# Two transformer layers: attention, top-two expert feed-forward, and an MLP

A Trainium2 kernel in raw Bass, and a series of changes to it. Each change is traced through the code, then its result is given.

The kernel runs two layers over 1024 tokens of 384 channels, with one hand-written program per engine ordered only by named semaphores. SP moves data: weights in, the split high and low halves of queries and keys from the two-slot buffer `stage` into `q_stack` and `k_stack`, the negated row maxima from `shift` into row 96 of `q_stack`, and the result out. The tensor engine does transposes, projections, scores, value sums and expert matmuls into the eight PSUM banks; the scalar engine does square roots, exponentials, GELU and the high halves; the vector engine does statistics, rotary embedding, low halves, maxima, gating and residual sums. The Pool engine fills constants, builds the bias tables `key_of` and `bias_of`, and adds the output bias. Attention buffers and feed-forward buffers share memory, and counts such as `l0proj_add` and `ff_add` separate the phases.

## The inputs

The reference program's inputs, by name, type and shape:

~~~text
x: float32 [1, 32, 32, 384]
L0_conv_qkv_w: float32 [1152, 384]
L0_conv_qkv_b: float32 [1152]
L0_conv_proj_w: float32 [384, 384]
L0_conv_proj_b: float32 [384]
L0_ffn_gate_w: float32 [8, 384]
L0_ffn_gate_b: float32 [8]
L0_ffn_w_fc: float32 [8, 1536, 384]
L0_ffn_b_fc: float32 [8, 1536]
L0_ffn_w_proj: float32 [8, 384, 1536]
L0_ffn_b_proj: float32 [8, 384]
L1_conv_wq: float32 [384, 384]
L1_conv_bq: float32 [384]
L1_conv_wk: float32 [384, 384]
L1_conv_bk: float32 [384]
L1_conv_wv: float32 [384, 384]
L1_conv_bv: float32 [384]
L1_conv_wo: float32 [384, 384]
L1_conv_bo: float32 [384]
L1_conv_attn_biases: float32 [12, 2]
L1_conv_ln1_g: float32 [384]
L1_conv_ln1_b: float32 [384]
L1_conv_ln3_g: float32 [384]
L1_conv_ln3_b: float32 [384]
L1_conv_w1: float32 [384, 1536]
L1_conv_b1: float32 [1536]
L1_conv_w2: float32 [1536, 384]
L1_conv_b2: float32 [384]
L1_ffn_gate_w: float32 [384, 6]
L1_ffn_gate_b: float32 [6]
L1_ffn_w1: float32 [6, 384, 1536]
L1_ffn_b1: float32 [6, 1536]
L1_ffn_w2: float32 [6, 1536, 384]
L1_ffn_b2: float32 [6, 384]
~~~

## The kernel

This version passes the check below.

~~~python
from contextlib import ExitStack
import numpy as np
import concourse.bass as bass
from concourse import mybir
F32 = mybir.dt.float32
F32R = mybir.dt.float32r
BF16 = mybir.dt.bfloat16
U32 = mybir.dt.uint32
ALU = mybir.AluOpType
ACT = mybir.ActivationFunctionType
AX = mybir.AxisListType
P = 128
T = 1024
C = 384
F = 1536
NT = T // P
NC_ = C // P
NF = F // P
H = 12
D = C // H
HPC = P // D
SCALE = float(D) ** -0.5
HALF = 512
NH = T // HALF
S = 64
ROPE = 8
E0, E1 = 8, 6
QUARTER = 256
NQ = T // QUARTER
ROW_MAX = 96
P_RING = 3
LEAD = 14
NEG = 2
def build(nc, a, out):
    with ExitStack() as ctx:
        program(nc, a, out, ctx)
def maxima_order():
    order = []
    for h in range(H):
        for t in range(NT):
            order.append(("tile", h, t))
            if h and t == NEG - 1:
                order.append(("turn", h - 1, 0))
    order.append(("turn", H - 1, 0))
    return order
def program(nc, a, out, ctx):
    def sb(name, shape, dt=F32, where=ctx):
        return where.enter_context(nc.sbuf_tensor(name, shape, dt))
    def sem(name):
        return ctx.enter_context(nc.semaphore(name))
    LN_PE = {0: 0, 1: NT, 3: 2 * NT, 4: 3 * NT, 5: 4 * NT}
    XN = {k: NT * k for k in range(6)}
    x_res = sb("x_res", [P, NT, C])
    flat = sb("flat", [P, NT, C])
    xT = sb("xT", [P, NC_, T])
    xn = sb("xn", [P, 2, C])
    ident = sb("ident", [P, P])
    bn_raw = sb("bn_raw", [P, NT, 6])
    bn_mv = sb("bn_mv", [P, NT, 2])
    var_eps = sb("var_eps", [P, NT])
    std = sb("std", [P, NT])
    rstd0 = sb("rstd0", [P, NT])
    newton = sb("newton", [P, NT])
    rstd = sb("rstd", [P, NT])
    affine = sb("affine", [P, 2, 2, NC_])
    attT = xT
    with ExitStack() as att:
        q_stack = sb("q_stack", [P, H, T], F32R, att)
        k_stack = sb("k_stack", [P, H, T], F32R, att)
        v_tok = sb("v_tok", [P, NT, C], F32, att)
        w_qkv = sb("w_qkv", [P, NC_, 3 * C], F32, att)
        w_o = sb("w_o", [P, NC_, C], F32, att)
        b_qkv = sb("b_qkv", [P, 3 * C], F32, att)
        b_o = sb("b_o", [P, C], F32, att)
        ones_v = sb("ones_v", [P, D], F32, att)
        neg_max = sb("neg_max", [P, H, NT], F32, att)
        row_max = sb("row_max", [P, H, NT], F32, att)
        variate = sb("variate", [P, 12, H], F32, att)
        key_of = sb("key_of", [P, P], BF16, att)
        bias_of = sb("bias_of", [P, H, P], BF16, att)
        trig = sb("trig", [P, 2, NT, ROPE], F32, att)
        shift = sb("shift", [NT, 2, P], F32R, att)
        with ExitStack() as early:
            stage = sb("stage", [P, 2, 4, NC_, QUARTER], F32R, early)
            qk_tok = sb("qk_tok", [P, 2 * C], F32, early)
            rot = sb("rot", [P, 4, H, ROPE], F32, early)
        probs = sb("probs", [P, P_RING, T], F32, att)
        rden = sb("rden", [D, NH, HALF], F32, att)
    with ExitStack() as ff:
        w1 = [sb(f"w1_{i}", [P, NC_, F], F32, ff) for i in range(2)]
        w2 = [sb(f"w2_{i}", [P, NF, C], F32, ff) for i in range(2)]
        hT = sb("hT", [P, 2, NF, HALF], F32, ff)
        b1 = sb("b1", [P, 15, NF], F32, ff)
        b2 = sb("b2", [8, C], F32, ff)
        w_gate = sb("w_gate", [P, NC_, 8], F32, ff)
        b_gate = sb("b_gate", [P, 8], F32, ff)
        scores = sb("scores", [P, NT, 8], F32, ff)
        top = sb("top", [P, NT, 8], F32, ff)
        top_i = sb("top_i", [P, NT, 8], U32, ff)
        top_f = sb("top_f", [P, NT, 2], F32, ff)
        lanes = sb("lanes", [P, 8], F32, ff)
        gates = sb("gates", [P, 4, NT], F32, ff)
        comb = sb("comb", [P, NT, 8], F32, ff)
        comb2 = sb("comb2", [P, NT, 8], F32, ff)
        combT = sb("combT", [8, T], F32, ff)
        ones_row = sb("ones_row", [1, P], F32, ff)
    bank = ctx.enter_context(nc.psum_tensor("bank", [P, 8, HALF], F32))
    G = {}
    def named(name):
        if name not in G:
            G[name] = sem(name)
        return G[name]
    loads = {}
    block = ctx.enter_context(nc.Block())
    @block.sync
    def _(sp):
        def load(name, dst, src):
            sp.dma_start(dst, src).then_inc(named(name), 16)
            loads[name] = loads.get(name, 0) + 16
        def attention_weights(n, pre):
            load(f"{pre}w", w_qkv[:, :, :], a[f"{pre}qkv"].rearrange("(c p) n -> p c n", p=P))
            load(f"{pre}w", b_qkv[:, :], a[f"{pre}bqkv"].partition_broadcast(P))
            load(f"{pre}w2", w_o[:, :, :], a[f"{pre}wo"].rearrange("(c p) n -> p c n", p=P))
            load(f"{pre}w2", b_o[:, :], a[f"{pre}bo"].partition_broadcast(P))
        def stacks(n, pre):
            for qr in range(NQ):
                done = named(f"{pre}stack{qr % 2}")
                sp.wait_ge(named(f"{pre}lo"), 2 * (qr + 1))
                tok = slice(qr * QUARTER, (qr + 1) * QUARTER)
                for j in range(HPC):
                    for stack, rows, kind in ((q_stack, 0, 0), (q_stack, 1, 1), (q_stack, 2, 0),
                                              (k_stack, 0, 2), (k_stack, 1, 2), (k_stack, 2, 3)):
                        sp.dma_start(stack[D * rows:D * rows + D, j:H:HPC, tok].bitcast(F32),
                                     stage[D * j:D * j + D, qr % 2, kind, :, :].bitcast(F32)).then_inc(done, 16)
            for h in range(H):
                sp.wait_ge(named(f"{pre}shift"), h + 1)
                sp.dma_start(q_stack[ROW_MAX:ROW_MAX + 1, h, :].rearrange("p (t q) -> p t q", t=NT).bitcast(F32),
                             shift[:, h % 2, :].bitcast(F32)).then_inc(named(f"{pre}shifted{h % 2}"), 16)
        def expert_weights(u, w1_src, w2_src):
            if u >= 2:
                sp.wait_ge(named("ff_y"), NT * (u - 1))
            load(f"ffw{u % 2}", w1[u % 2][:, :, :], w1_src.rearrange("(c p) n -> p c n", p=P))
            load(f"ffw{u % 2}", w2[u % 2][:, :, :], w2_src.rearrange("(c p) n -> p c n", p=P))
        for half in range(2):
            load("x_in", x_res[:, 4 * half:4 * half + 4, :],
                 a["x"][half * HALF:half * HALF + HALF, :].rearrange("(t p) c -> p t c", p=P))
        load("const", affine[:, :, :, :], a["affine"])
        attention_weights(0, "l0")
        stacks(0, "l0")
        sp.wait_ge(named("l0proj_add"), NT)
        load("ffc", b1[:, :, :], a["b1"])
        load("ffc", b2[:, :], a["l0b2"])
        load("ffc", w_gate[:, :, :], a["l0gate_w"].rearrange("(c p) n -> p c n", p=P))
        load("ffc", b_gate[:, :], a["l0gate_b"].partition_broadcast(P))
        for e in range(E0):
            expert_weights(e, a["l0w1"][e], a["l0w2"][e])
        sp.wait_ge(named("ff_add"), NT * E0)
        attention_weights(1, "l1")
        load("l1trig", trig[:, :, :, :], a["trig"])
        load("l1bias", variate[:, 0:2, :], a["attn_biases"].partition_broadcast(P))
        stacks(1, "l1")
        sp.wait_ge(named("l1proj_add"), NT)
        load("ffc", b1[:, :, :], a["b1"])
        load("ffc", b2[0:1, :], a["mlp_b2"])
        expert_weights(E0, a["mlp_w1"], a["mlp_w2"])
        expert_weights(E0 + 1, a["l1w1"][0], a["l1w2"][0])
        sp.wait_ge(named("ff_add"), NT * (E0 + 1))
        load("ffc", b2[0:E1, :], a["l1b2"])
        load("ffc", w_gate[:, :, 0:E1], a["l1gate_w"].rearrange("(c p) n -> p c n", p=P))
        load("ffc", b_gate[:, 0:E1], a["l1gate_b"].partition_broadcast(P))
        for e in range(1, E1):
            expert_weights(E0 + 1 + e, a["l1w1"][e], a["l1w2"][e])
        for t in range(NT):
            sp.wait_ge(named("ff_add"), NT * (E0 + E1) + t + 1)
            sp.dma_start(out[t * P:(t + 1) * P, :], x_res[:, t, :]).then_inc(named("stored"), 16)
        sp.wait_ge(named("stored"), 16 * NT)
    FFC = [64, 96, 144]
    def variate_tables(pool):
        done = named("vt")
        n = [0]
        def step(ins):
            n[0] += 1
            ins.then_inc(done, 1)
            pool.wait_ge(done, n[0])
        pool.wait_ge(named("l1bias"), 16)
        diff, p1, p2, p3 = (variate[:, i, :] for i in (2, 3, 4, 5))
        r1, r2 = (variate[:, i, :] for i in (6, 7))
        step(pool.tensor_tensor(diff, variate[:, 0, :], variate[:, 1, :], ALU.subtract))
        step(pool.tensor_scalar(diff, diff, float(D) ** 0.5, 0.0, ALU.mult, ALU.add))
        pieces = bias_of[:, 0, 0:3 * H].rearrange("p (i h) -> p i h", i=3)
        step(pool.tensor_copy(pieces[:, 0, :], diff))
        step(pool.tensor_copy(p1, pieces[:, 0, :]))
        step(pool.tensor_tensor(r1, diff, p1, ALU.subtract))
        step(pool.tensor_copy(pieces[:, 1, :], r1))
        step(pool.tensor_copy(p2, pieces[:, 1, :]))
        step(pool.tensor_tensor(r2, r1, p2, ALU.subtract))
        step(pool.tensor_copy(pieces[:, 2, :], r2))
        step(pool.tensor_copy(p3, pieces[:, 2, :]))
        own = variate[:, 8, :]
        for i, piece in ((9, p1), (10, p2), (11, p3)):
            lo = 2 * (i - 9)
            step(pool.affine_select(out=variate[:, i, :], in_=piece, compare_op=ALU.is_ge, fill=0.0, base=-lo,
                                    pattern=[[0, H]], channel_multiplier=1))
            step(pool.affine_select(out=variate[:, i, :], in_=variate[:, i, :], compare_op=ALU.is_ge, fill=0.0,
                                    base=lo + 1, pattern=[[0, H]], channel_multiplier=-1))
        step(pool.tensor_tensor(own, variate[:, 9, :], variate[:, 10, :], ALU.add))
        step(pool.tensor_tensor(own, own, variate[:, 11, :], ALU.add))
        step(pool.memset(key_of[:, :], 0.0))
        for i in range(3):
            for v in range(2):
                step(pool.affine_select(out=key_of[:, S * v:S * v + S], in_=key_of[:, S * v:S * v + S],
                                        compare_op=ALU.not_equal, fill=1.0, base=-(2 * i + v),
                                        pattern=[[0, S]], channel_multiplier=1))
        for h in range(H):
            pool.tensor_scalar(bias_of[:, h, :], key_of[:, :], own[:, h:h + 1], None,
                               ALU.mult).then_inc(named("bias_of"), 1)
    @block.gpsimd
    def _(pool):
        pool.memset(ident[:, :], 0.0).then_inc(named("id0"), 1)
        pool.wait_ge(named("id0"), 1)
        pool.affine_select(out=ident[:, :], in_=ident[:, :], compare_op=ALU.not_equal, fill=1.0, base=0,
                           pattern=[[-1, P]], channel_multiplier=1).then_inc(named("ident"), 1)
        pool.wait_ge(named("ident"), 1)
        for n, pre in enumerate(("l0", "l1")):
            if n:
                pool.wait_ge(named("ff_add"), NT * E0)
            pool.memset(k_stack[ROW_MAX:ROW_MAX + 1, :, :].bitcast(F32), 1.0).then_inc(named("ones"), 1)
            pool.wait_ge(named("ones"), 2 * n + 1)
            pool.memset(ones_v[:, :], 1.0).then_inc(named("ones"), 1)
            if n:
                variate_tables(pool)
            pool.wait_ge(named("ones"), 2 * n + 2)
            acc = flat if n else x_res
            pool.wait_ge(named(f"{pre}w2"), 32)
            pool.wait_ge(named("xn"), NT * (4 if n else 1))
            for t in range(NT):
                pool.tensor_tensor(acc[:, t, :], acc[:, t, :], b_o[:, :], ALU.add).then_inc(named(f"{pre}bo"), 1)
            if not n:
                pool.wait_ge(named("l0proj_add"), NT)
            else:
                pool.wait_ge(named("l1proj_add"), NT)
            pool.memset(ones_row[:, :], 1.0).then_inc(named("ones_row"), 1)
            pool.iota(lanes[:, :], pattern=[[1, 8]], base=0, channel_multiplier=0,
                      allow_small_or_imprecise_dtypes=True).then_inc(named("lanes"), 1)
    @block.vector
    def _(dve):
        chain = [0]
        def step(ins):
            chain[0] += 1
            ins.then_inc(named("dve_chain"), 1)
            dve.wait_ge(named("dve_chain"), chain[0])
        def stats(src, t):
            step(dve.bn_stats(bn_raw[:, t, :], src[:, t, :]))
            dve.bn_aggr(bn_mv[:, t, :], bn_raw[:, t, :]).then_inc(named("stats"), 1)
        def normalize(k, src, eps, dst=None):
            dve.wait_ge(named("stats"), NT * (k + 1))
            dve.tensor_scalar(var_eps[:, :], bn_mv[:, :, 1], eps, None, ALU.add).then_inc(named("var"), 1)
            dve.wait_ge(named("std"), k + 1)
            step(dve.reciprocal(rstd0[:, :], std[:, :]))
            step(dve.tensor_tensor(newton[:, :], rstd0[:, :], rstd0[:, :], ALU.mult))
            step(dve.tensor_tensor(newton[:, :], newton[:, :], var_eps[:, :], ALU.mult))
            step(dve.tensor_scalar(newton[:, :], newton[:, :], -0.5, 1.5, ALU.mult, ALU.add))
            step(dve.tensor_tensor(rstd[:, :], newton[:, :], rstd0[:, :], ALU.mult))
            for t in range(NT):
                if dst is None:
                    seq = LN_PE[k] + t
                    if seq >= 2:
                        dve.wait_ge(named("ln_tr"), seq - 1)
                to = dst[:, t, :] if dst is not None else xn[:, t % 2, :]
                dve.tensor_scalar(to, src[:, t, :], bn_mv[:, t, 0:1], rstd[:, t:t + 1],
                                  ALU.subtract, ALU.mult).then_inc(named("xn"), 1)
        def qkv(n, pre):
            dve.wait_ge(named(f"{pre}w"), 32)
            if n:
                dve.wait_ge(named("l1trig"), 16)
            for t in range(NT + 1):
                if t < NT:
                    b = 3 * (t % 2)
                    dve.wait_ge(named(f"{pre}qkv_mm"), t + 1)
                    if t:
                        dve.wait_ge(named(f"{pre}qk_tr"), t)
                    for i in range(2):
                        ins = dve.tensor_tensor(qk_tok[:, C * i:C * i + C], bank[:, b + i, 0:C],
                                                b_qkv[:, C * i:C * i + C], ALU.add)
                    if n:
                        step(ins)
                        ins = rope(t)
                    ins.then_inc(named(f"{pre}qk"), 1)
                    dve.tensor_tensor(v_tok[:, t, :], bank[:, b + 2, 0:C], b_qkv[:, 2 * C:3 * C],
                                      ALU.add).then_inc(named(f"{pre}v"), 1)
                if t:
                    u = t - 1
                    dve.wait_ge(named(f"{pre}hi"), u + 1)
                    if u % 2 == 0 and u >= 4:
                        dve.wait_ge(named(f"{pre}stack{u // 2 % 2}"), 16 * 24 * (u // 4))
                    for i in range(2):
                        tok = slice(P * (u % 2), P * (u % 2) + P)
                        ins = dve.tensor_tensor(stage[:, u // 2 % 2, 2 * i + 1, :, tok],
                                                bank[:, 6 + i, 0:C].rearrange("p (c q) -> p c q", c=NC_),
                                                stage[:, u // 2 % 2, 2 * i, :, tok].bitcast(F32), ALU.subtract)
                    ins.then_inc(named(f"{pre}lo"), 1)
        def rope(t):
            cos = trig[:, 0, t, :].unsqueeze(1).to_broadcast([P, H, ROPE])
            sin = trig[:, 1, t, :].unsqueeze(1).to_broadcast([P, H, ROPE])
            for i in range(2):
                qk = qk_tok[:, C * i:C * i + C].rearrange("p (h d) -> p h d", h=H)
                x1, x2 = qk[:, :, 0:ROPE], qk[:, :, D // 2:D // 2 + ROPE]
                dve.tensor_tensor(rot[:, 0], x1, cos, ALU.mult)
                dve.tensor_tensor(rot[:, 1], x2, sin, ALU.mult)
                dve.tensor_tensor(rot[:, 2], x2, cos, ALU.mult)
                step(dve.tensor_tensor(rot[:, 3], x1, sin, ALU.mult))
                dve.tensor_tensor(x1, rot[:, 0], rot[:, 1], ALU.subtract)
                ins = dve.tensor_tensor(x2, rot[:, 2], rot[:, 3], ALU.add)
                if i == 0:
                    step(ins)
            return ins
        def attention(n, pre):
            order = maxima_order()
            at = [0]
            def maxima(count):
                for _ in range(count):
                    if at[0] == len(order):
                        return
                    kind, h, t = order[at[0]]
                    dve.wait_ge(named(f"{pre}mx_mm"), at[0] + 1)
                    pair = 2 * (at[0] % 2)
                    if kind == "tile":
                        ins = dve.tensor_reduce(row_max[:, h, t:t + 1], bank[:, pair:pair + 2, :], AX.XY, ALU.max)
                        ins.then_inc(named(f"{pre}mx_read"), 1)
                        if t == NT - 1:
                            dve.wait_ge(named(f"{pre}mx_read"), NT * (h + 1))
                            dve.tensor_scalar(neg_max[:, h, :], row_max[:, h, :], -1.0, None,
                                              ALU.mult).then_inc(named(f"{pre}neg"), 1)
                    else:
                        if h >= 2:
                            dve.wait_ge(named(f"{pre}shifted{h % 2}"), 16 * (h // 2))
                        dve.tensor_copy(shift[:, h % 2, :], bank[0:NT, pair, 0:P]).then_inc(named(f"{pre}shift"), 1)
                    at[0] += 1
            def finish(h):
                dve.wait_ge(named(f"{pre}pv"), NT * (h + 1))
                j, c = h % HPC, h // HPC
                for half in range(NH):
                    b = 6 + (h + half) % 2
                    acc = bank[64 * half:64 * half + D, b, :]
                    den = bank[64 * half + D:64 * half + 2 * D, b, :]
                    r = rden[:, half, :]
                    step(dve.reciprocal(r, den))
                    ins = dve.tensor_tensor(attT[D * j:D * j + D, c, half * HALF:half * HALF + HALF], acc, r, ALU.mult)
                    ins.then_inc(named(f"{pre}att"), 1)
            maxima(LEAD)
            for h in range(H):
                for kt in range(NT):
                    maxima(1 + (kt == 0))
                    if kt == 2 and h:
                        finish(h - 1)
            maxima(len(order))
            finish(H - 1)
        def project(n, pre, acc):
            for t in range(NT):
                dve.wait_ge(named(f"{pre}proj"), t + 1)
                dve.wait_ge(named(f"{pre}bo"), NT)
                dve.tensor_tensor(acc[:, t, :], acc[:, t, :], bank[:, t % 4, 0:C],
                                  ALU.add).then_inc(named(f"{pre}proj_add"), 1)
                dve.wait_ge(named(f"{pre}proj_add"), t + 1)
                if n:
                    step(dve.tensor_tensor(x_res[:, t, :], x_res[:, t, :], acc[:, t, :], ALU.add))
                stats(acc, t)
        def gating(k, n_e, ffc):
            dve.wait_ge(named("ffc"), ffc)
            if n_e < 8:
                step(dve.memset(scores[:, :, n_e:8], -3.0e38))
            for t in range(NT):
                dve.wait_ge(named("gate_mm"), NT * k + t + 1)
                step(dve.tensor_tensor(scores[:, t, 0:n_e], bank[:, 4 + t % 2, 0:n_e], b_gate[:, 0:n_e], ALU.add))
                step(dve.max(top[:, t, :], scores[:, t, :]))
                dve.max_index(top_i[:, t, :], top[:, t, :], scores[:, t, :]).then_inc(named("gate_top"), 1)
            dve.wait_ge(named("gate_top"), NT * (k + 1))
            dve.wait_ge(named("lanes"), k + 1)
            step(dve.tensor_copy(top_f[:, :, :], top_i[:, :, 0:2]))
            dve.tensor_tensor(gates[:, 0, :], top[:, :, 1], top[:, :, 0], ALU.subtract).then_inc(named("gap"), 1)
            dve.wait_ge(named("gap_exp"), k + 1)
            step(dve.tensor_scalar(gates[:, 2, :], gates[:, 1, :], 1.0, None, ALU.add))
            step(dve.reciprocal(gates[:, 3, :], gates[:, 2, :]))
            step(dve.tensor_tensor(gates[:, 2, :], gates[:, 1, :], gates[:, 3, :], ALU.mult))
            for t in range(NT):
                step(dve.tensor_scalar(comb2[:, t, :], lanes[:, :], top_f[:, t, 0:1], gates[:, 3, t:t + 1],
                                       ALU.is_equal, ALU.mult))
                step(dve.tensor_scalar(comb[:, t, :], lanes[:, :], top_f[:, t, 1:2], gates[:, 2, t:t + 1],
                                       ALU.is_equal, ALU.mult))
                dve.tensor_tensor(comb[:, t, :], comb[:, t, :], comb2[:, t, :], ALU.add).then_inc(named("comb"), 1)
            for t in range(NT):
                dve.wait_ge(named("comb_tr"), NT * k + t + 1)
                dve.tensor_copy(combT[:, t * P:(t + 1) * P], bank[0:8, 4 + t % 2, 0:P]).then_inc(named("combT"), 1)
            for t in range(NT):
                dve.wait_ge(named("b2_mm"), NT * k + t + 1)
                dve.tensor_tensor(x_res[:, t, :], x_res[:, t, :], bank[:, 6 + t % 2, 0:C],
                                  ALU.add).then_inc(named("b2_add"), 1)
            dve.wait_ge(named("b2_add"), NT * (k + 1))
        def feed_forward(u, expert, last):
            for t in range(NT):
                dve.wait_ge(named("ff_y"), NT * u + t + 1)
                y = bank[:, 4 + t % 2, 0:C]
                if expert is None:
                    ins = dve.tensor_tensor(x_res[:, t, :], x_res[:, t, :], y, ALU.add)
                else:
                    ins = dve.scalar_tensor_tensor(out=x_res[:, t, :], in0=y, scalar=comb[:, t, expert:expert + 1],
                                                   in1=x_res[:, t, :], op0=ALU.mult, op1=ALU.add)
                ins.then_inc(named("ff_add"), 1)
                if last:
                    dve.wait_ge(named("ff_add"), NT * u + t + 1)
                    stats(x_res, t)
            dve.wait_ge(named("ff_add"), NT * (u + 1))
        dve.wait_ge(named("x_in"), 32)
        for t in range(NT):
            stats(x_res, t)
        normalize(0, x_res, 1e-6)
        qkv(0, "l0")
        attention(0, "l0")
        project(0, "l0", x_res)
        dve.wait_ge(named("l0proj_add"), NT)
        normalize(1, x_res, 1e-5)
        gating(0, E0, FFC[0])
        for e in range(E0):
            feed_forward(e, e, e == E0 - 1)
        normalize(2, x_res, 1e-6, flat)
        dve.wait_ge(named("xn"), 3 * NT)
        for t in range(NT):
            stats(flat, t)
        normalize(3, flat, 1e-5)
        qkv(1, "l1")
        attention(1, "l1")
        project(1, "l1", flat)
        dve.wait_ge(named("l1proj_add"), NT)
        normalize(4, flat, 1e-5)
        feed_forward(E0, None, True)
        normalize(5, x_res, 1e-5)
        gating(1, E1, FFC[2])
        for e in range(E1):
            feed_forward(E0 + 1 + e, e, False)
    @block.scalar
    def _(act):
        def root(k):
            act.wait_ge(named("var"), k + 1)
            act.activation(std[:, :], var_eps[:, :], ACT.Sqrt).then_inc(named("std"), 1)
        def to_xT(k, aff=None):
            if aff is not None:
                act.wait_ge(named("const"), 16)
            for t in range(NT):
                act.wait_ge(named("ln_tr"), LN_PE[k] + t + 1)
                tok = slice(t * P, (t + 1) * P)
                if aff is None:
                    ins = act.activation(xT[:, :, tok], bank[:, t % 4, 0:C].rearrange("p (c q) -> p c q", c=NC_),
                                         ACT.Copy)
                else:
                    for c in range(NC_):
                        ins = act.activation(xT[:, c, tok], bank[:, t % 4, c * P:(c + 1) * P], ACT.Identity,
                                             scale=affine[:, aff, 0, c:c + 1], bias=affine[:, aff, 1, c:c + 1])
                ins.then_inc(named("xT"), 1)
        def high_halves(n, pre):
            for t in range(NT):
                act.wait_ge(named(f"{pre}qk_tr"), t + 1)
                if t % 2 == 0 and t >= 4:
                    act.wait_ge(named(f"{pre}stack{t // 2 % 2}"), 16 * 24 * (t // 4))
                for i in range(2):
                    ins = act.activation(stage[:, t // 2 % 2, 2 * i, :, P * (t % 2):P * (t % 2) + P],
                                         bank[:, 6 + i, 0:C].rearrange("p (c q) -> p c q", c=NC_), ACT.Copy)
                ins.then_inc(named(f"{pre}hi"), 1)
        def softmax(n, pre):
            for i in range(2):
                act.wait_ge(named(f"{pre}stack{i}"), 16 * 24 * NQ // 2)
            for u in range(H * NT):
                act.wait_ge(named(f"{pre}st"), u + 1)
                if u >= P_RING:
                    act.wait_ge(named(f"{pre}pv"), u - P_RING + 1)
                act.activation(probs[:, u % P_RING, :], bank[:, 4:6, :].rearrange("p a b -> p (a b)"), ACT.Exp,
                               scale=SCALE).then_inc(named(f"{pre}exp"), 1)
        def gelu(u, func, row, ffc):
            act.wait_ge(named("ffc"), ffc)
            for half in range(NH):
                v = NH * u + half
                if v >= 2:
                    act.wait_ge(named("ff_y"), (NT // NH) * (v - 1))
                for f in range(NF):
                    act.wait_ge(named("ff_h"), NF * v + f + 1)
                    act.activation(hT[:, v % 2, f, :], bank[:, f % 4, :], func,
                                   bias=b1[:, row, f:f + 1]).then_inc(named("ff_g"), 1)
        def gap(k):
            act.wait_ge(named("gap"), k + 1)
            act.activation(gates[:, 1, :], gates[:, 0, :], ACT.Exp).then_inc(named("gap_exp"), 1)
        root(0)
        to_xT(0)
        high_halves(0, "l0")
        softmax(0, "l0")
        root(1)
        to_xT(1)
        gap(0)
        for e in range(E0):
            gelu(e, ACT.Gelu_apprx_tanh, e, FFC[0])
        root(2)
        root(3)
        to_xT(3, 0)
        high_halves(1, "l1")
        softmax(1, "l1")
        root(4)
        to_xT(4, 1)
        gelu(E0, ACT.Gelu, 14, FFC[1])
        root(5)
        to_xT(5)
        gap(1)
        for e in range(E1):
            gelu(E0 + 1 + e, ACT.Gelu, E0 + e, FFC[2])
    @block.tensor
    def _(pe):
        def transposes(k):
            pe.wait_ge(named("ident"), 1)
            for t in range(NT):
                pe.wait_ge(named("xn"), XN[k] + t + 1)
                if t >= 4:
                    pe.wait_ge(named("xT"), LN_PE[k] + t - 3)
                for c in range(NC_):
                    ins = pe.transpose(bank[:, t % 4, c * P:(c + 1) * P], xn[:, t % 2, c * P:(c + 1) * P], ident[:, :])
                ins.then_inc(named("ln_tr"), 1)
            pe.wait_ge(named("xT"), LN_PE[k] + NT)
        def qkv(n, pre):
            pe.wait_ge(named(f"{pre}w"), 32)
            for t in range(NT + 1):
                if t < NT:
                    b = 3 * (t % 2)
                    if t >= 2:
                        pe.wait_ge(named(f"{pre}v"), t - 1)
                    for i in range(3):
                        for c in range(NC_):
                            ins = pe.matmul(bank[:, b + i, 0:C], xT[:, c, t * P:(t + 1) * P],
                                            w_qkv[:, c, C * i:C * i + C], start=(c == 0), stop=(c == NC_ - 1))
                    ins.then_inc(named(f"{pre}qkv_mm"), 1)
                if t:
                    u = t - 1
                    pe.wait_ge(named(f"{pre}qk"), u + 1)
                    if u:
                        pe.wait_ge(named(f"{pre}lo"), u)
                    for i in range(2):
                        for c in range(NC_):
                            ins = pe.transpose(bank[:, 6 + i, c * P:(c + 1) * P],
                                               qk_tok[:, C * i + c * P:C * i + c * P + P], ident[:, :])
                    ins.then_inc(named(f"{pre}qk_tr"), 1)
            pe.wait_ge(named(f"{pre}lo"), NT)
            pe.wait_ge(named(f"{pre}v"), NT)
        def attention(n, pre):
            order = maxima_order()
            at = [0]
            for i in range(2):
                pe.wait_ge(named(f"{pre}stack{i}"), 16 * 24 * NQ // 2)
            pe.wait_ge(named("ones"), 2 * (n + 1))
            if n:
                pe.wait_ge(named("bias_of"), H)
            def maxima(count):
                for _ in range(count):
                    if at[0] == len(order):
                        return
                    kind, h, t = order[at[0]]
                    if at[0] >= 2:
                        was, h2, t2 = order[at[0] - 2]
                        if was == "tile":
                            pe.wait_ge(named(f"{pre}mx_read"), NT * h2 + t2 + 1)
                        else:
                            pe.wait_ge(named(f"{pre}shift"), h2 + 1)
                    pair = 2 * (at[0] % 2)
                    tok = slice(t * P, (t + 1) * P)
                    if kind == "tile":
                        own = t // (HALF // P)
                        for half in range(NH):
                            diag = n and half == own
                            ins = pe.matmul(bank[:, pair + half, :], q_stack[0:ROW_MAX, h, tok],
                                            k_stack[0:ROW_MAX, h, half * HALF:half * HALF + HALF],
                                            start=True, stop=not diag)
                            if diag:
                                o = t * P - own * HALF
                                ins = pe.matmul(bank[:, pair + half, o:o + P], bias_of[:, h, :], key_of[:, :],
                                                start=False, stop=True)
                    else:
                        pe.wait_ge(named(f"{pre}neg"), h + 1)
                        ins = pe.transpose(bank[0:NT, pair, 0:P], neg_max[:, h, :], ident[:, :])
                    ins.then_inc(named(f"{pre}mx_mm"), 1)
                    at[0] += 1
            def values(u):
                h, kt = divmod(u, NT)
                pe.wait_ge(named(f"{pre}exp"), u + 1)
                if kt == 0 and h >= 2:
                    pe.wait_ge(named(f"{pre}att"), NH * (h - 1))
                for half in range(NH):
                    b = 6 + (h + half) % 2
                    p = probs[:, u % P_RING, half * HALF:half * HALF + HALF]
                    o = 64 * half
                    pe.matmul(bank[o:o + D, b, :], v_tok[:, kt, D * h:D * h + D], p,
                              start=(kt == 0), stop=(kt == NT - 1))
                    ins = pe.matmul(bank[o + D:o + 2 * D, b, :], ones_v[:, :], p,
                                    start=(kt == 0), stop=(kt == NT - 1))
                ins.then_inc(named(f"{pre}pv"), 1)
            maxima(LEAD)
            for u in range(H * NT):
                h, kt = divmod(u, NT)
                if kt == 0:
                    pe.wait_ge(named(f"{pre}shifted{h % 2}"), 16 * (h // 2 + 1))
                if u:
                    pe.wait_ge(named(f"{pre}exp"), u)
                own = kt // (HALF // P)
                for half in range(NH):
                    diag = n and half == own
                    ins = pe.matmul(bank[:, 4 + half, :], k_stack[0:ROW_MAX + 1, h, kt * P:(kt + 1) * P],
                                    q_stack[0:ROW_MAX + 1, h, half * HALF:half * HALF + HALF],
                                    start=True, stop=not diag)
                    if diag:
                        o = kt * P - own * HALF
                        ins = pe.matmul(bank[:, 4 + half, o:o + P], key_of[:, :], bias_of[:, h, :],
                                        start=False, stop=True)
                ins.then_inc(named(f"{pre}st"), 1)
                maxima(1 + (kt == 0))
                if u:
                    values(u - 1)
            values(H * NT - 1)
        def project(n, pre):
            pe.wait_ge(named(f"{pre}att"), NH * H)
            pe.wait_ge(named(f"{pre}w2"), 32)
            for t in range(NT):
                if t >= 4:
                    pe.wait_ge(named(f"{pre}proj_add"), t - 3)
                for c in range(NC_):
                    ins = pe.matmul(bank[:, t % 4, 0:C], attT[:, c, t * P:(t + 1) * P], w_o[:, c, :],
                                    start=(c == 0), stop=(c == NC_ - 1))
                ins.then_inc(named(f"{pre}proj"), 1)
        def gating(k, n_e, ffc):
            pe.wait_ge(named("ffc"), ffc)
            for t in range(NT):
                if t >= 2:
                    pe.wait_ge(named("gate_top"), NT * k + t - 1)
                for c in range(NC_):
                    ins = pe.matmul(bank[:, 4 + t % 2, 0:n_e], xT[:, c, t * P:(t + 1) * P], w_gate[:, c, 0:n_e],
                                    start=(c == 0), stop=(c == NC_ - 1))
                ins.then_inc(named("gate_mm"), 1)
            for t in range(NT):
                pe.wait_ge(named("comb"), NT * k + t + 1)
                if t >= 2:
                    pe.wait_ge(named("combT"), NT * k + t - 1)
                pe.transpose(bank[0:8, 4 + t % 2, 0:P], comb[:, t, :], ident[:, :]).then_inc(named("comb_tr"), 1)
            for t in range(NT):
                pe.wait_ge(named("combT"), NT * k + t + 1)
                if t >= 2:
                    pe.wait_ge(named("b2_add"), NT * k + t - 1)
                pe.matmul(bank[:, 6 + t % 2, 0:C], combT[0:n_e, t * P:(t + 1) * P], b2[0:n_e, :],
                          start=True, stop=True).then_inc(named("b2_mm"), 1)
        def hidden(v):
            u, half = divmod(v, NH)
            pe.wait_ge(named(f"ffw{u % 2}"), 32 * (u // 2 + 1))
            for f in range(NF):
                if v or f >= 4:
                    pe.wait_ge(named("ff_g"), NF * v + f - 3)
                for c in range(NC_):
                    ins = pe.matmul(bank[:, f % 4, :], w1[u % 2][:, c, f * P:(f + 1) * P],
                                    xT[:, c, half * HALF:half * HALF + HALF], start=(c == 0), stop=(c == NC_ - 1))
                ins.then_inc(named("ff_h"), 1)
        def outputs(v, bias):
            u, half = divmod(v, NH)
            for i in range(NT // NH):
                t = NT // NH * half + i
                g = NT * u + t
                if g >= 2:
                    pe.wait_ge(named("ff_add"), g - 1)
                if bias:
                    pe.matmul(bank[:, 4 + t % 2, 0:C], ones_row[0:1, :], b2[0:1, :], start=True, stop=False)
                for f in range(NF):
                    if i == 0:
                        pe.wait_ge(named("ff_g"), NF * v + f + 1)
                    ins = pe.matmul(bank[:, 4 + t % 2, 0:C], hT[:, v % 2, f, i * P:(i + 1) * P],
                                    w2[u % 2][:, f, :], start=(f == 0 and not bias), stop=(f == NF - 1))
                ins.then_inc(named("ff_y"), 1)
        def feed_forward(us, bias=False):
            vs = [NH * u + half for u in us for half in range(NH)]
            for i, v in enumerate(vs):
                hidden(v)
                if i:
                    outputs(vs[i - 1], bias)
            outputs(vs[-1], bias)
        transposes(0)
        qkv(0, "l0")
        attention(0, "l0")
        project(0, "l0")
        transposes(1)
        gating(0, E0, FFC[0])
        feed_forward(range(E0))
        transposes(3)
        qkv(1, "l1")
        attention(1, "l1")
        project(1, "l1")
        transposes(4)
        pe.wait_ge(named("ffc"), FFC[1])
        pe.wait_ge(named("ones_row"), 2)
        feed_forward([E0], True)
        transposes(5)
        gating(1, E1, FFC[2])
        feed_forward(range(E0 + 1, E0 + 1 + E1))
def kernel(**inputs):
    import concourse.bacc as bacc
    from concourse.bass_utils import run_bass_kernel_spmd
    i = {k: np.asarray(v) for k, v in inputs.items()}
    def turned(w):
        return np.ascontiguousarray(np.swapaxes(w, -1, -2))
    def by_channel(v, n):
        return np.ascontiguousarray(np.moveaxis(v.reshape(v.shape[:-1] + (n, P)), -1, 0))
    half = D // 2
    pair = np.arange(ROPE, dtype=np.float32)
    angles = np.arange(T, dtype=np.float32)[:, None] / (np.float32(10000.0) ** (np.float32(2.0) * pair / np.float32(D)))
    trig = np.stack([np.cos(angles), np.sin(angles)]).astype(np.float32).reshape(2, NT, P, ROPE).transpose(2, 0, 1, 3)
    arrays = {
        "x": i["x"].reshape(T, C),
        "trig": trig,
        "affine": np.stack([by_channel(np.stack([i["L1_conv_ln1_g"], i["L1_conv_ln1_b"]]), NC_),
                            by_channel(np.stack([i["L1_conv_ln3_g"], i["L1_conv_ln3_b"]]), NC_)], axis=1),
        "l0qkv": turned(i["L0_conv_qkv_w"]), "l0bqkv": i["L0_conv_qkv_b"],
        "l0wo": turned(i["L0_conv_proj_w"]), "l0bo": i["L0_conv_proj_b"],
        "l0gate_w": turned(i["L0_ffn_gate_w"]), "l0gate_b": i["L0_ffn_gate_b"],
        "l0w1": turned(i["L0_ffn_w_fc"]), "l0w2": turned(i["L0_ffn_w_proj"]), "l0b2": i["L0_ffn_b_proj"],
        "b1": by_channel(np.concatenate([i["L0_ffn_b_fc"], i["L1_ffn_b1"], i["L1_conv_b1"][None]]), NF),
        "l1qkv": np.concatenate([i["L1_conv_wq"], i["L1_conv_wk"], i["L1_conv_wv"]], axis=1),
        "l1bqkv": np.concatenate([i["L1_conv_bq"], i["L1_conv_bk"], i["L1_conv_bv"]]),
        "l1wo": i["L1_conv_wo"], "l1bo": i["L1_conv_bo"],
        "attn_biases": turned(i["L1_conv_attn_biases"]),
        "mlp_w1": i["L1_conv_w1"], "mlp_w2": i["L1_conv_w2"], "mlp_b2": i["L1_conv_b2"][None],
        "l1gate_w": i["L1_ffn_gate_w"], "l1gate_b": i["L1_ffn_gate_b"],
        "l1w1": i["L1_ffn_w1"], "l1w2": i["L1_ffn_w2"], "l1b2": i["L1_ffn_b2"],
    }
    nc = bacc.Bacc("TRN2", target_bir_lowering=False, num_devices=1)
    arrays = {f"in_{k}": np.ascontiguousarray(v) for k, v in arrays.items()}
    aps = {k[3:]: nc.dram_tensor(k, v.shape, mybir.dt.from_np(v.dtype), kind="ExternalInput").ap()
           for k, v in arrays.items()}
    out = nc.dram_tensor("out_x", (T, C), F32, kind="ExternalOutput").ap()
    build(nc, aps, out)
    r = run_bass_kernel_spmd(nc, [arrays], core_ids=[0])
    return r.results[0]["out_x"].reshape(1, 32, 32, C)
~~~

## The check

Each version is built for the chip and then run in the instruction-level simulator with its race detector on. The run must end, and the outputs must be finite and agree with the reference within bounds. A version can fail by a data race (a PSUM bank conflict among them), a semaphore race, a deadlock, NaN or inf, wrong values, a read of memory that it has not written, or a refusal by the build. The simulator fills memory that was never written with NaN and refuses most reads of bytes that still belong to an earlier tile.

## Change 1, to the kernel above

~~~diff
--- before.py
+++ after.py
@@ -229,7 +229,6 @@
             pool.memset(ones_v[:, :], 1.0).then_inc(named("ones"), 1)
             if n:
                 variate_tables(pool)
-            pool.wait_ge(named("ones"), 2 * n + 2)
             acc = flat if n else x_res
             pool.wait_ge(named(f"{pre}w2"), 32)
             pool.wait_ge(named("xn"), NT * (4 if n else 1))
~~~

The change removes the Pool engine's wait for `ones` to reach `2 * n + 2`, which stood between the memset of `ones_v` and the additions of `b_o`. Two things are to be checked: whether the tensor engine's own wait on `ones` orders its reads of `ones_v` after that memset, and whether the second pass's wait for `2 * n + 1` can be met only once its `k_stack` memset has finished.

The memset of `ones_v` carries its layer's second `ones` increment, and `ones_v` is read only by the matmuls of `values`. Before its first matmul in `attention`, the tensor engine executes `pe.wait_ge(named("ones"), 2 * (n + 1))`. In layer 0 the value is 2. Only two increments are issued by then, since the Pool's next ones follow `pool.wait_ge(named("ff_add"), NT * E0)`, a count of 64 that lies behind layer 0's attention. In layer 1 the value is 4, the program's total. Each wait therefore includes the memset. The additions after the removed line touch `acc` and `b_o` only, and `ones_row` and `lanes` are written behind the projection, hence behind the same attention.

In the second pass `2 * n + 1` is 3. Layer 0's two memsets and layer 1's `k_stack` memset are the only increments issued before that wait; the fourth comes after it. A count of 3 needs all three, so the `k_stack` memset has finished. Layer 0's readers of `ones_v` also precede `ff_add` at 64, so rewriting it is ordered.

Verdict: it passes the check.

Result: the version passed the check.

## Change 2, to the kernel above

~~~diff
--- before.py
+++ after.py
@@ -123,8 +123,8 @@
             load(f"{pre}w2", w_o[:, :, :], a[f"{pre}wo"].rearrange("(c p) n -> p c n", p=P))
             load(f"{pre}w2", b_o[:, :], a[f"{pre}bo"].partition_broadcast(P))
         def stacks(n, pre):
+            done = named(f"{pre}stack")
             for qr in range(NQ):
-                done = named(f"{pre}stack{qr % 2}")
                 sp.wait_ge(named(f"{pre}lo"), 2 * (qr + 1))
                 tok = slice(qr * QUARTER, (qr + 1) * QUARTER)
                 for j in range(HPC):
@@ -311,8 +311,6 @@
                 step(dve.tensor_tensor(rot[:, 3], x1, sin, ALU.mult))
                 dve.tensor_tensor(x1, rot[:, 0], rot[:, 1], ALU.subtract)
                 ins = dve.tensor_tensor(x2, rot[:, 2], rot[:, 3], ALU.add)
-                if i == 0:
-                    step(ins)
             return ins
         def attention(n, pre):
             order = maxima_order()
@@ -333,7 +331,7 @@
                                               ALU.mult).then_inc(named(f"{pre}neg"), 1)
                     else:
                         if h >= 2:
-                            dve.wait_ge(named(f"{pre}shifted{h % 2}"), 16 * (h // 2))
+                            dve.wait_ge(named(f"{pre}shifted"), 16 * (h - 1))
                         dve.tensor_copy(shift[:, h % 2, :], bank[0:NT, pair, 0:P]).then_inc(named(f"{pre}shift"), 1)
                     at[0] += 1
             def finish(h):
@@ -460,14 +458,13 @@
             for t in range(NT):
                 act.wait_ge(named(f"{pre}qk_tr"), t + 1)
                 if t % 2 == 0 and t >= 4:
-                    act.wait_ge(named(f"{pre}stack{t // 2 % 2}"), 16 * 24 * (t // 4))
+                    act.wait_ge(named(f"{pre}stack"), 16 * 24 * (t // 2 - 1))
                 for i in range(2):
                     ins = act.activation(stage[:, t // 2 % 2, 2 * i, :, P * (t % 2):P * (t % 2) + P],
                                          bank[:, 6 + i, 0:C].rearrange("p (c q) -> p c q", c=NC_), ACT.Copy)
                 ins.then_inc(named(f"{pre}hi"), 1)
         def softmax(n, pre):
-            for i in range(2):
-                act.wait_ge(named(f"{pre}stack{i}"), 16 * 24 * NQ // 2)
+            act.wait_ge(named(f"{pre}stack"), 16 * 24 * NQ)
             for u in range(H * NT):
                 act.wait_ge(named(f"{pre}st"), u + 1)
                 if u >= P_RING:
@@ -548,8 +545,7 @@
         def attention(n, pre):
             order = maxima_order()
             at = [0]
-            for i in range(2):
-                pe.wait_ge(named(f"{pre}stack{i}"), 16 * 24 * NQ // 2)
+            pe.wait_ge(named(f"{pre}stack"), 16 * 24 * NQ)
             pe.wait_ge(named("ones"), 2 * (n + 1))
             if n:
                 pe.wait_ge(named("bias_of"), H)
@@ -600,7 +596,7 @@
             for u in range(H * NT):
                 h, kt = divmod(u, NT)
                 if kt == 0:
-                    pe.wait_ge(named(f"{pre}shifted{h % 2}"), 16 * (h // 2 + 1))
+                    pe.wait_ge(named(f"{pre}shifted"), 16 * (h + 1))
                 if u:
                     pe.wait_ge(named(f"{pre}exp"), u)
                 own = kt // (HALF // P)
~~~

The change gives `stacks` one `stack` semaphore, rewrites several waits to `stack` and `shifted`, and drops the `step` between the two passes of `rope`. Two things are to be checked: whether every `stack` and `shifted` name waited on is one that a DMA in `stacks` increments, and whether the second pass of `rope` writes `rot` only after the first pass has read it.

`HPC` is 4, so each quarter issues 24 DMAs, every one adding 16 to `stack`. The row DMAs still add to `shifted{h % 2}`, so nothing increments the `shifted` awaited in `attention`, nor the `stack{u // 2 % 2}` still awaited in the vector engine's `qkv`. Ahead of these stands `high_halves` at `t = 4` of layer 0, which waits for `stack` at 384 and then overwrites slot 0 of `stage`. The fifth `qk_tr` it also needs follows the tensor engine's wait for `lo` at 4, and that count releases quarter 1 on SP as well. Up to 48 DMAs can then be in flight, so quarter 1 can supply part of the 384 while a quarter 0 DMA still reads slot 0. The Trainium skill's page "DMA: Bandwidth & Descriptors" describes this loss when DMAs in flight share a semaphore.

In `rope`, the second pass's `rot[:, 0]` product now has no wait behind the first pass's subtract, a second fault. `rope` runs only in layer 1, and the vector engine's `stack0` wait needs `hi` at 5, so the ambiguous scalar wait comes first.

Verdict: it fails with a semaphore race.

Result: the version failed with a semaphore race.

~~~text
SemaphoreRace: Activation (I-2394) waits for semaphore $104 l0stack >= 384, which can be met by SP (I-60) (incremented it to 16), SP (I-61) (incremented it to 32), SP (I-62) (incremented it to 48), SP (I-63) (incremented it to 64), SP (I-64) (incremented it to 80), SP (I-65) (incremented it to 96), SP (I-66) (incremented it to 112), SP (I-67) (incremented it to 128), SP (I-68) (incremented it to 144), SP (I-69) (incremented it to 160), SP (I-70) (incremented it to 176), SP (I-71) (incremented it to 192), SP (I-72) (incremented it to 208), SP (I-73) (incremented it to 224), SP (I-74) (incremented it to 240), SP (I-75) (incremented it to 256), SP (I-76) (incremented it to 272), SP (I-77) (incremented it to 288), SP (I-78) (incremented it to 304), SP (I-79) (incremented it to 320), SP (I-80) (incremented it to 336), SP (I-81) (incremented it to 352), SP (I-82) (incremented it to 368), SP (I-83) (incremented it to 384) and also by SP (I-67) (incremented it to 128), SP (I-68) (incremented it to 144), SP (I-69) (incremented it to 160), SP (I-70) (incremented it to 176), SP (I-71) (incremented it to 192), SP (I-72) (incremented it to 208), SP (I-73) (incremented it to 224), SP (I-74) (incremented it to 240), SP (I-75) (incremented it to 256), SP (I-76) (incremented it to 272), SP (I-77) [cut]
~~~

## Change 3, to the kernel above

~~~diff
--- before.py
+++ after.py
@@ -123,8 +123,8 @@
             load(f"{pre}w2", w_o[:, :, :], a[f"{pre}wo"].rearrange("(c p) n -> p c n", p=P))
             load(f"{pre}w2", b_o[:, :], a[f"{pre}bo"].partition_broadcast(P))
         def stacks(n, pre):
+            done = named(f"{pre}stack")
             for qr in range(NQ):
-                done = named(f"{pre}stack{qr % 2}")
                 sp.wait_ge(named(f"{pre}lo"), 2 * (qr + 1))
                 tok = slice(qr * QUARTER, (qr + 1) * QUARTER)
                 for j in range(HPC):
@@ -135,7 +135,7 @@
             for h in range(H):
                 sp.wait_ge(named(f"{pre}shift"), h + 1)
                 sp.dma_start(q_stack[ROW_MAX:ROW_MAX + 1, h, :].rearrange("p (t q) -> p t q", t=NT).bitcast(F32),
-                             shift[:, h % 2, :].bitcast(F32)).then_inc(named(f"{pre}shifted{h % 2}"), 16)
+                             shift[:, h % 2, :].bitcast(F32)).then_inc(named(f"{pre}shifted"), 16)
         def expert_weights(u, w1_src, w2_src):
             if u >= 2:
                 sp.wait_ge(named("ff_y"), NT * (u - 1))
@@ -292,7 +292,7 @@
                     u = t - 1
                     dve.wait_ge(named(f"{pre}hi"), u + 1)
                     if u % 2 == 0 and u >= 4:
-                        dve.wait_ge(named(f"{pre}stack{u // 2 % 2}"), 16 * 24 * (u // 4))
+                        dve.wait_ge(named(f"{pre}stack"), 16 * 24 * (u // 2 - 1))
                     for i in range(2):
                         tok = slice(P * (u % 2), P * (u % 2) + P)
                         ins = dve.tensor_tensor(stage[:, u // 2 % 2, 2 * i + 1, :, tok],
@@ -333,7 +333,7 @@
                                               ALU.mult).then_inc(named(f"{pre}neg"), 1)
                     else:
                         if h >= 2:
-                            dve.wait_ge(named(f"{pre}shifted{h % 2}"), 16 * (h // 2))
+                            dve.wait_ge(named(f"{pre}shifted"), 16 * (h - 1))
                         dve.tensor_copy(shift[:, h % 2, :], bank[0:NT, pair, 0:P]).then_inc(named(f"{pre}shift"), 1)
                     at[0] += 1
             def finish(h):
@@ -460,14 +460,13 @@
             for t in range(NT):
                 act.wait_ge(named(f"{pre}qk_tr"), t + 1)
                 if t % 2 == 0 and t >= 4:
-                    act.wait_ge(named(f"{pre}stack{t // 2 % 2}"), 16 * 24 * (t // 4))
+                    act.wait_ge(named(f"{pre}stack"), 16 * 24 * (t // 2 - 1))
                 for i in range(2):
                     ins = act.activation(stage[:, t // 2 % 2, 2 * i, :, P * (t % 2):P * (t % 2) + P],
                                          bank[:, 6 + i, 0:C].rearrange("p (c q) -> p c q", c=NC_), ACT.Copy)
                 ins.then_inc(named(f"{pre}hi"), 1)
         def softmax(n, pre):
-            for i in range(2):
-                act.wait_ge(named(f"{pre}stack{i}"), 16 * 24 * NQ // 2)
+            act.wait_ge(named(f"{pre}stack"), 16 * 24 * NQ)
             for u in range(H * NT):
                 act.wait_ge(named(f"{pre}st"), u + 1)
                 if u >= P_RING:
@@ -548,8 +547,7 @@
         def attention(n, pre):
             order = maxima_order()
             at = [0]
-            for i in range(2):
-                pe.wait_ge(named(f"{pre}stack{i}"), 16 * 24 * NQ // 2)
+            pe.wait_ge(named(f"{pre}stack"), 16 * 24 * NQ)
             pe.wait_ge(named("ones"), 2 * (n + 1))
             if n:
                 pe.wait_ge(named("bias_of"), H)
@@ -600,7 +598,7 @@
             for u in range(H * NT):
                 h, kt = divmod(u, NT)
                 if kt == 0:
-                    pe.wait_ge(named(f"{pre}shifted{h % 2}"), 16 * (h // 2 + 1))
+                    pe.wait_ge(named(f"{pre}shifted"), 16 * (h + 1))
                 if u:
                     pe.wait_ge(named(f"{pre}exp"), u)
                 own = kt // (HALF // P)
~~~

The change replaces the paired semaphores `stack0`/`stack1` and `shifted0`/`shifted1` by one `stack` and one `shifted` per layer, with waits on cumulative counts. Two things are to be checked: whether each `stack` count guarding reuse of `stage` can be reached only when the earlier quarter's DMAs have all landed, and whether each `shifted` count implies the same for the `shift` row concerned.

SP issues 24 DMAs per quarter, 384 counts on `stack`, and between quarters waits only for `lo`. In layer 0 at `t = 4`, `high_halves` waits for 16 * 24 * 1 = 384 and then overwrites slot 0 of `stage`, quarter 0's source. It gets there after `qk_tr` reaches 5, which follows `lo` at 4, the count that also releases quarter 1. With 48 DMAs issued, increments of quarter 1 can complete the 384 while quarter 0 is still reading. The Trainium skill's page "DMA: Bandwidth & Descriptors" asks for one semaphore per in-flight slot for this reason. The vector engine's equal wait at `u = 4` comes after `hi` at 5, so the scalar wait is the first ambiguous one.

Each head adds 16 to `shifted`. Before head `h` the tensor engine has issued at most 14 + 9h items of `maxima_order`, while the turn of head `h + 1` has index 9h + 19, or 107 for the last. So `16 * (h + 1)` needs every row DMA issued so far. The vector engine's copy for head `h` follows the previous head's wait, so its `shift` row is free. Only the reuse of `stage` breaks.

Verdict: it fails with a semaphore race.

Result: the version failed with a semaphore race.

~~~text
SemaphoreRace: Activation (I-2402) waits for semaphore $104 l0stack >= 384, which can be met by SP (I-60) (incremented it to 16), SP (I-61) (incremented it to 32), SP (I-62) (incremented it to 48), SP (I-63) (incremented it to 64), SP (I-64) (incremented it to 80), SP (I-65) (incremented it to 96), SP (I-66) (incremented it to 112), SP (I-67) (incremented it to 128), SP (I-68) (incremented it to 144), SP (I-69) (incremented it to 160), SP (I-70) (incremented it to 176), SP (I-71) (incremented it to 192), SP (I-72) (incremented it to 208), SP (I-73) (incremented it to 224), SP (I-74) (incremented it to 240), SP (I-75) (incremented it to 256), SP (I-76) (incremented it to 272), SP (I-77) (incremented it to 288), SP (I-78) (incremented it to 304), SP (I-79) (incremented it to 320), SP (I-80) (incremented it to 336), SP (I-81) (incremented it to 352), SP (I-82) (incremented it to 368), SP (I-83) (incremented it to 384) and also by SP (I-67) (incremented it to 128), SP (I-68) (incremented it to 144), SP (I-69) (incremented it to 160), SP (I-70) (incremented it to 176), SP (I-71) (incremented it to 192), SP (I-72) (incremented it to 208), SP (I-73) (incremented it to 224), SP (I-74) (incremented it to 240), SP (I-75) (incremented it to 256), SP (I-76) (incremented it to 272), SP (I-77) [cut]
~~~
